# Per-slot completion semaphores for the transposing loads of the FFN phase, with the waits of the Tensor and Vector engines rewritten to match

A Trainium2 kernel in raw Bass, reviewed for correctness before it was run.

## The reference

~~~python
import numpy as np
import jax
import jax.numpy as jnp
def _softmax(x, axis=-1):
    return jax.nn.softmax(x, axis=axis)
def _gelu(x):
    return jax.nn.gelu(x, approximate=True)
def _silu(x):
    return jax.nn.silu(x)
def _sigmoid(x):
    return jax.nn.sigmoid(x)
def _layernorm(x, axis=-1, eps=1e-05):
    m = jnp.mean(x, axis=axis, keepdims=True)
    v = jnp.var(x, axis=axis, keepdims=True)
    return (x - m) / jnp.sqrt(v + eps)
def _scatter_add(tgt, idx, src, axis=0):
    return tgt.at[idx].add(src)
def _segment_sum(src, seg, n):
    return jax.ops.segment_sum(src, seg, n)
kernel_name = 'mk_xattn_ffn_d1_seqx_r4_dc12c7'
def setup_inputs(seed: int=0):
    np.random.seed(seed)
    _w = jnp.asarray
    def _rec_inputs():
        import jax
        import jax.numpy as jnp
        _rk = jax.random.key(seed)
        x = -0.0003929 + 0.9999 * jax.random.normal(jax.random.fold_in(_rk, 1), (16, 256, 512), jnp.float32)
        _lenS = 256 - jax.random.randint(jax.random.fold_in(_rk, 7), (16,), 0, max(1, 256 // 4) + 1, jnp.int32)
        _lenS2 = 256 - jax.random.randint(jax.random.fold_in(_rk, 8), (16,), 0, max(1, 256 // 4) + 1, jnp.int32)
        _ctx_2048P = jax.random.normal(jax.random.fold_in(_rk, 11), (16, 16, 512), jnp.float32)
        _ctx_2048c = jax.random.dirichlet(jax.random.fold_in(_rk, 511), 0.3 * jnp.ones((16,), jnp.float32), (16, 256))
        _ctx_2048t = jnp.einsum('bsk,bkd->bsd', _ctx_2048c, _ctx_2048P)
        _ctx_2048t = _ctx_2048t * jax.lax.rsqrt(jnp.mean(jnp.square(_ctx_2048t)) + 1e-12) * 0.953939
        ctx_2048 = 2.81802e-05 + 1.00001 * (_ctx_2048t + 0.3 * jax.random.normal(jax.random.fold_in(_rk, 611), (16, 256, 512), jnp.float32))
        return (x, ctx_2048)
    x, ctx_2048 = _rec_inputs()
    def _L0_xattn_setup():
        import jax, jax.numpy as jnp
        import numpy as np
        B, S, D = (8, 256, 512)
        H, HD = (16, 128)
        key = jax.random.key(seed)
        ks = jax.random.split(key, 6)
        fan_in = 1.0 / np.sqrt(D)
        return {'inputs_q': jax.random.normal(ks[0], (B, S, D), jnp.float32), 'inputs_kv': jax.random.normal(ks[1], (B, S, D), jnp.float32), 'Wq': jax.random.normal(ks[2], (D, H * HD), jnp.float32) * fan_in, 'Wk': jax.random.normal(ks[3], (D, H * HD), jnp.float32) * fan_in, 'Wv': jax.random.normal(ks[4], (D, H * HD), jnp.float32) * fan_in, 'Wo': jax.random.normal(ks[5], (H * HD, D), jnp.float32) * (1.0 / np.sqrt(H * HD))}
    _L0_xattn_all = _L0_xattn_setup()
    _L0_xattn_in = {k: v for k, v in _L0_xattn_all.items() if k in ('Wq', 'Wk', 'Wv', 'Wo')}
    del _L0_xattn_all
    def _L0_ffn_setup():
        import jax, jax.numpy as jnp
        import numpy as np
        BLOCK = 32
        SCALE_EMAX = 127.0
        def _quantize_elem(x, ebits, mfrac, max_norm):
            ax = jnp.abs(x)
            priv = jnp.floor(jnp.log2(jnp.where(ax == 0, 1.0, ax)))
            min_exp = float(-2 ** (ebits - 1) + 2)
            priv = jnp.maximum(priv, min_exp)
            scale = jnp.exp2(priv - mfrac)
            q = jnp.round(x / scale) * scale
            return jnp.clip(q, -max_norm, max_norm)
        def _quantize_mx(x, ebits, mfrac, emax_elem, max_norm):
            shp = x.shape
            xb = x.reshape(shp[:-1] + (shp[-1] // BLOCK, BLOCK))
            amax = jnp.max(jnp.abs(xb), axis=-1, keepdims=True)
            sexp = jnp.floor(jnp.log2(jnp.where(amax == 0, 1.0, amax))) - emax_elem
            sexp = jnp.clip(sexp, -SCALE_EMAX, SCALE_EMAX)
            scale = jnp.exp2(sexp)
            q = _quantize_elem(xb / scale, ebits, mfrac, max_norm) * scale
            return q.reshape(shp)
        def _q_act(x):
            return _quantize_mx(x, 2, 3.0, 2.0, 7.5)
        def _q_w(w):
            return _quantize_mx(w, 2, 1.0, 2.0, 6.0)
        def _mx_linear(x, w):
            return jnp.einsum('bsh,oh->bso', _q_act(x), _q_w(w))
        key = jax.random.key(seed)
        k1, k2, k3, k4 = jax.random.split(key, 4)
        B, S, H, I = (1, 1024, 512, 2048)
        x = jax.random.normal(k1, (B, S, H), dtype=jnp.float32)
        w_gate = jax.random.normal(k2, (I, H), dtype=jnp.float32) * 0.02
        w_up = jax.random.normal(k3, (I, H), dtype=jnp.float32) * 0.02
        w_down = jax.random.normal(k4, (H, I), dtype=jnp.float32) * 0.02
        return {'x': x, 'w_gate': w_gate, 'w_up': w_up, 'w_down': w_down}
    _L0_ffn_all = _L0_ffn_setup()
    _L0_ffn_in = {k: v for k, v in _L0_ffn_all.items() if k in ('w_gate', 'w_up', 'w_down')}
    del _L0_ffn_all
    return {'x': x, 'ctx_2048': ctx_2048, 'L0_xattn_Wq': _L0_xattn_in['Wq'], 'L0_xattn_Wk': _L0_xattn_in['Wk'], 'L0_xattn_Wv': _L0_xattn_in['Wv'], 'L0_xattn_Wo': _L0_xattn_in['Wo'], 'L0_ffn_w_gate': _L0_ffn_in['w_gate'], 'L0_ffn_w_up': _L0_ffn_in['w_up'], 'L0_ffn_w_down': _L0_ffn_in['w_down']}
def reference(x, ctx_2048, L0_xattn_Wq, L0_xattn_Wk, L0_xattn_Wv, L0_xattn_Wo, L0_ffn_w_gate, L0_ffn_w_up, L0_ffn_w_down):
    import jax
    import jax.numpy as jnp
    def _L0_xattn_ref(inputs_q, inputs_kv, Wq, Wk, Wv, Wo):
        import jax, jax.numpy as jnp
        import numpy as np
        B, S, D = (8, 256, 512)
        H, HD = (16, 128)
        b, sq, _ = inputs_q.shape
        skv = inputs_kv.shape[1]
        q = (inputs_q @ Wq).reshape(b, sq, H, HD) * (1.0 / np.sqrt(HD))
        k = (inputs_kv @ Wk).reshape(b, skv, H, HD)
        v = (inputs_kv @ Wv).reshape(b, skv, H, HD)
        scores = jnp.einsum('bqhd,bkhd->bhqk', q, k)
        attn = jax.nn.softmax(scores, axis=-1)
        ctx = jnp.einsum('bhqk,bkhd->bqhd', attn, v).reshape(b, sq, H * HD)
        return ctx @ Wo
    def _L0_ffn_ref(x, w_gate, w_up, w_down):
        import jax, jax.numpy as jnp
        import numpy as np
        BLOCK = 32
        SCALE_EMAX = 127.0
        def _quantize_elem(x, ebits, mfrac, max_norm):
            ax = jnp.abs(x)
            priv = jnp.floor(jnp.log2(jnp.where(ax == 0, 1.0, ax)))
            min_exp = float(-2 ** (ebits - 1) + 2)
            priv = jnp.maximum(priv, min_exp)
            scale = jnp.exp2(priv - mfrac)
            q = jnp.round(x / scale) * scale
            return jnp.clip(q, -max_norm, max_norm)
        def _quantize_mx(x, ebits, mfrac, emax_elem, max_norm):
            shp = x.shape
            xb = x.reshape(shp[:-1] + (shp[-1] // BLOCK, BLOCK))
            amax = jnp.max(jnp.abs(xb), axis=-1, keepdims=True)
            sexp = jnp.floor(jnp.log2(jnp.where(amax == 0, 1.0, amax))) - emax_elem
            sexp = jnp.clip(sexp, -SCALE_EMAX, SCALE_EMAX)
            scale = jnp.exp2(sexp)
            q = _quantize_elem(xb / scale, ebits, mfrac, max_norm) * scale
            return q.reshape(shp)
        def _q_act(x):
            return _quantize_mx(x, 2, 3.0, 2.0, 7.5)
        def _q_w(w):
            return _quantize_mx(w, 2, 1.0, 2.0, 6.0)
        def _mx_linear(x, w):
            return jnp.einsum('bsh,oh->bso', _q_act(x), _q_w(w))
        gate = _mx_linear(x, w_gate)
        up = _mx_linear(x, w_up)
        inter = jax.nn.silu(gate) * up
        return _mx_linear(inter, w_down)
    x = x + _L0_xattn_ref(_layernorm(x, axis=-1), ctx_2048, L0_xattn_Wq, L0_xattn_Wk, L0_xattn_Wv, L0_xattn_Wo)
    x = x + _L0_ffn_ref(_layernorm(x, axis=-1), L0_ffn_w_gate, L0_ffn_w_up, L0_ffn_w_down)
    return x
_drawn_inputs = setup_inputs
def setup_inputs(seed=0):
    import zlib
    import numpy as np
    out = dict(_drawn_inputs(seed))
    spreads = {}
    factors = {}
    for name, (base, spread) in spreads.items():
        noise = np.random.default_rng([zlib.crc32(name.encode()), seed]).standard_normal(out[name].shape)
        drawn = base * np.exp(spread * noise) if base else spread * noise
        out[name] = jnp.asarray(drawn.astype(out[name].dtype))
    for name, factor in factors.items():
        out[name] = (out[name] * factor).astype(out[name].dtype)
    return out
~~~

## The kernel before

This version failed with a semaphore race:

~~~text
SemaphoreRace: SP (I-435) increments semaphore 184:xqT_loaded from 16 to 32 and is not ordered after PE (I-12650)'s wait for it >= 16, which can be met by SP (I-427) (incremented it to 16) and also by this update: on hardware the wait may pass after either.
~~~

Parts that the change does not touch are left out, as marked.

~~~python
import numpy as np
import concourse.bass as bass
from concourse import mybir
from contextlib import ExitStack
F32 = mybir.dt.float32
F16 = mybir.dt.float16
BF16 = mybir.dt.bfloat16
FP8 = mybir.dt.float8e4
I32 = mybir.dt.int32
ALU = mybir.AluOpType
ACT = mybir.ActivationFunctionType
AX_X = mybir.AxisListType.X
P = 128
B, S, D, H, HD, I = 16, 256, 512, 16, 128, 2048
BLOCK = 32
NBLK = D // BLOCK
KC = D // P
QUAD = 4
NQ = B * H // QUAD
QPB = H // QUAD
ROWS = S // QPB
TILES = B * S // P
CHUNKS = I // 512
FFN_TILES = 48
FFN_FROM, FFN_TO = QPB, QPB + FFN_TILES
PAIRS = 2 * TILES
WCHUNK = 8192
PIECE = 1024
PIECES = WCHUNK // PIECE
SLOTS = 4
EARLY = PIECES - QUAD
QK_AT, V_AT, O_AT = (0, 3, 4, 7), (1, 5), (2, 6)
X_SCALE, W_SCALE, V_SCALE, P_SCALE, C_SCALE = 8.0, 128.0, 8.0, 4096.0, 16.0
QK_OUT = HD ** -0.25 / (X_SCALE * W_SCALE)
V_OUT = V_SCALE / (X_SCALE * W_SCALE)
C_OUT = C_SCALE / (P_SCALE * V_SCALE)
O_OUT = 1.0 / (C_SCALE * W_SCALE)
EXP_MASK = 0x7F800000
TINY = 2.0 ** -100
PARTS = ((0, 0), (0, 1), (1, 0))
def build(nc, xq, kvt, wattn, wffn, xtok, out):
    xqs = nc.dram_tensor("x_scratch", (TILES, P, D), BF16, kind="Internal").ap()
    wqs = nc.dram_tensor("ffn_scratch", (FFN_TILES, P, 4 * P), BF16, kind="Internal").ap()
    ctx = ExitStack()
    with ctx:
        def sb(name, cols, dt, rows=P):
            return ctx.enter_context(nc.sbuf_tensor(name, [rows, cols], dt))
        def bank(name):
            return ctx.enter_context(nc.psum_tensor(name, [P, 512], F32))
        def sem(name):
            return ctx.enter_context(nc.semaphore(name))
# ... lines 52 to 105 left out
        inter = carve(4 * 512)
        iq = carve(4 * 512, BF16)
        iqT = carve(8 * 512, BF16)
        i8 = carve(4 * 512, FP8)
        xqT = carve(2 * D, BF16)
        dsum = carve(2 * D)
        i_amax, i_pow, i_inv = [sb(f"inner_{a}", 32, F32)[:, :] for a in ("amax", "pow", "inv")]
        i_scale = sb("inner_scale", 32, BF16)[:, :]
        FW = 2 * 2 * WCHUNK
        fw = wall[:, FW:FW + FFN_TILES * 512].bitcast(BF16)
        bS, bQK, bC, bV, bPT, bO, bX, bW = [bank(n) for n in
                                            ("b_s", "b_qk", "b_c", "b_v", "b_pt", "b_o", "b_x", "b_w")]
        pW = bPT[:, 0:256].bitcast(BF16)
        o_bank = [bO, bW]
        gate = [bPT, bQK]
        up = [bX, bV]
        first_bank = [bX, bW]
        names = """waited ident_ready zeroed first_x_loaded first_kv_loaded
            first_stats first_aggr first_step first_rstd first_xn first_tr first_hi first_kv_hi first_lo
            stage_loaded0 stage_loaded1 stage_loaded2 stage_loaded3 piece_hi piece_lo_even piece_lo_odd
            x_loaded kv_loaded stats_done aggr_done rstd_step rstd_done xn_ready x_tr x_hi x_lo kv_hi kv_lo
            s_done max_done exp_done sum_scaled rec_done
            qk_done qk_hi qk_lo c_done c_hi c_lo v_done v_hi v_lo p_hi p_lo pt_loaded o_done o_added
            acc_loaded x1_stored
            ffn_loaded ffn_amax ffn_pow ffn_scale ffn_inv ffn_y ffn_exp ffn_magic ffn_add ffn_sub ffn_clip ffn_q
            ffn_tr ffn_moved ffn_stored gate_up_resident down_resident
            t_stats t_aggr t_step t_rstd t_xn x_amax_done x_pow_done x_scale_done x_inv_done x_round x_clip x_q
            xq_stored xqT_loaded
            gu_done silu_done inner_done i_amax_done i_pow_done i_inv_done i_scale_done i_round_a i_round_b i_clip i_q
            iqT_loaded down_done d_moved out_stored"""
        sm = {n: sem(n) for n in names.split()}
        sm["first_loaded"] = [sem(f"first_loaded{pc}") for pc in range(PIECES)]
        block = ctx.enter_context(nc.Block())
        def wait_apart(eng, name, value):
            eng.wait_ge(sm[name], value)
            eng.sem_inc(sm["waited"], 1)
        def par_tile(buf, n):
            return buf[:, bass.ds((n & 4) * 512, 2048)].rearrange("p (t c h f) -> p t c h f", t=2, c=KC, h=2)
        def prep_slot(buf, m, part):
            v = buf[:, :].rearrange("p (u c h z f) -> p u z h c f", u=4, c=KC, h=2, z=2)
            return v[:, bass.ds((m >> 1) & 3, 1), bass.ds(m & 1, 1), part, :, :].rearrange("p u z c f -> p (u z c) f")
        def attn_w(n, part, off, size):
            return wall[:, bass.ds((n & 3) * (2 * WCHUNK) + part * WCHUNK + off, size)]
        def piece(chunk, pc, part):
            return wall[:, bass.ds(chunk * (2 * WCHUNK) + part * WCHUNK + pc * PIECE, PIECE)]
        def wait_split(eng, chunk, pc):
            eng.wait_ge(sm["piece_lo_odd" if pc % 2 else "piece_lo_even"], chunk * (PIECES // 2) + pc // 2 + 1)
        def staged(chunk, pc):
            if isinstance(chunk, int) and chunk == 0:
                return first_stage[:, pc * PIECE:(pc + 1) * PIECE]
            return stages[pc % SLOTS]
        def first_slot(buf, tile_, part):
            return buf[:, tile_ * 1024:(tile_ + 1) * 1024].rearrange("p (c h f) -> p h c f", c=KC, h=2)[:, part]
        def first_kv(m):
            return first_kv_rows[:, m * KC * ROWS:(m + 1) * KC * ROWS].rearrange("p (c f) -> p c f", c=KC)
        def half(buf, part, size=512):
            return buf[:, part * size:(part + 1) * size]
# ... lines 163 to 170 left out
        def _(eng):
# ... lines 172 to 194 left out
            def store_ffn(w):
                eng.wait_ge(sm["ffn_moved"], w + 1)
                eng.dma_start(wqs[bass.ds(w, 1), :, :].rearrange("g p f -> p (g f)"), wt[:, :]
                              ).then_inc(sm["ffn_stored"], 16)
            def ffn_quad(n, store=True, load=True):
                for k in range(QUAD):
                    transpose_p(4 * n + k, k % 2)
                    if store and k == 0:
                        store_ffn(n - FFN_FROM - 1)
                    if load and k == 1:
                        w = n - FFN_FROM
                        eng.wait_ge(sm["ffn_y"], w + 1)
                        load_ffn(w + 1)
            for n in range(QPB):
                for k in range(QUAD):
                    transpose_p(4 * n + k, k % 2)
                    for g in (EARLY + PIECES * n + 2 * k, EARLY + PIECES * n + 2 * k + 1):
                        if PIECES <= g < QPB * PIECES - SLOTS:
                            reload(g)
            load_ffn(0)
            ffn_quad(FFN_FROM, store=False)
            with eng.Fori(FFN_FROM + 1, FFN_TO - 1) as n:
                ffn_quad(n)
            ffn_quad(FFN_TO - 1, load=False)
            ffn_quad(FFN_TO, load=False)
            with eng.Fori(FFN_TO + 1, NQ - 4) as n:
                ffn_quad(n, store=False, load=False)
            for n in range(NQ - 4, NQ):
                ffn_quad(n, store=False, load=False)
            def load_x_tile(t, at):
                if not isinstance(t, int) or t >= 2:
                    wait_apart(eng, "gu_done", 4 * (t - 1))
                wait_apart(eng, "xq_stored", 16 * (t + 1))
                eng.dma_start_transpose(half(xqT, at).rearrange("p (c f) -> p c f", c=KC),
                                        xqs[bass.ds(t, 1), :, :].rearrange("g p f -> p (g f)")
                                        ).then_inc(sm["xqT_loaded"], 16)
            def transpose_inner(v, at):
                wait_apart(eng, "i_q", v + 1)
                if not isinstance(v, int) or v >= 4:
                    wait_apart(eng, "down_done", v - 3)
                eng.dma_start_transpose(half(iqT, at, 1024).rearrange("p (j f) -> p j f", j=8),
                                        half(iq, at % 2, 1024)).then_inc(sm["iqT_loaded"], 16)
            def tile(t, at, more=True):
                if more:
                    load_x_tile(t + 1, 1 - at)
                for h in range(2):
                    transpose_inner(2 * t + h, 2 * at + h)
            load_x_tile(0, 0)
            transpose_p(4 * NQ, 0)
            tile(0, 0)
            tile(1, 1)
            with eng.Fori(1, TILES // 2 - 1) as m:
                for a in range(2):
                    tile(2 * m + a, a)
            tile(TILES - 2, 0)
            tile(TILES - 1, 1, more=False)
        @block.gpsimd
        def _(eng):
            eng.memset(ident[:, :], 0.0).then_inc(sm["ident_ready"], 1)
            eng.memset(identb[:, :], 0.0).then_inc(sm["ident_ready"], 1)
            eng.memset(powers[:, 0:1], -0.5).then_inc(sm["ident_ready"], 1)
            eng.memset(powers[:, 1:2], 1e-5).then_inc(sm["ident_ready"], 1)
            eng.wait_ge(sm["ident_ready"], 4)
            for m in (ident, identb):
                eng.affine_select(out=m[:, :], in_=m[:, :], compare_op=ALU.not_equal, fill=1.0, base=0,
                                  pattern=[[-1, P]], channel_multiplier=1).then_inc(sm["ident_ready"], 1)
            for z in (qk, probT, vbuf):
                eng.memset(z[:, :].bitcast(F32), 0.0).then_inc(sm["zeroed"], 1)
            def load_x(r):
# ... lines 264 to 286 left out
            def prep(r):
                rstd(ROWS, 1, "aggr_done", "rstd_step", "rstd_done", r)
                wait_apart(eng, "xn_ready", r + 1)
                load_x(r + 1)
                split = 0 if not isinstance(r, int) or r >= QPB else QUAD // 2 if r == QPB - 1 else QUAD
                for k in range(QUAD):
                    if k == 2:
# ... lines 294 to 321 left out
            def x_round(t, j):
                wait_apart(eng, "x_inv_done", t + 1)
                if not isinstance(t, int) or t > 0:
                    wait_apart(eng, "x_clip", t)
                eng.tensor_tensor(by_block(x8), by_block(half(xn, j)), spread(x_inv), ALU.mult, saturate=False
                                  ).then_inc(sm["x_round"], 1)
            def x_rescale(t):
# ... lines 329 to 332 left out
                eng.dma_start(xqs[bass.ds(t, 1), :, :].rearrange("g p f -> p (g f)"), xq_b
                              ).then_inc(sm["xq_stored"], 16)
            def store_x1(b, slot):
                wait_apart(eng, "o_added", 2 * (b + 1))
                eng.dma_start(out[bass.ds(2 * b, 2), :, :].rearrange("t p d -> p t d"), slot
                              ).then_inc(sm["x1_stored"], 16)
            def batch(s, ffn=False, more=True, prepare=True):
                slot = acc[:, bass.ds((s & 1) * 2 * D, 2 * D)].rearrange("p (t d) -> p t d", t=2)
                first_s = isinstance(s, int) and s == 0
                for q in range(QPB):
# ... lines 343 to 347 left out
                    if q == 0 and not first_s:
                        store_x1(s - 1, slot)
                        if not isinstance(s, int) or s > 1:
                            x_rescale(2 * s - 3)
                    if q == 1 and not first_s:
# ... lines 353 to 371 left out
            batch(0)
            batch(1, ffn=True)
            with eng.Fori(2, 13) as s:
                batch(s, ffn=True)
            with eng.Fori(13, 15) as s:
                batch(s)
            batch(B - 1, more=False, prepare=False)
            x_rescale(2 * B - 3)
            store_x1(B - 1, acc[:, 0:2 * D].rearrange("p (t d) -> p t d", t=2))
            def round_b(v, h):
                wait_apart(eng, "i_inv_done", v + 1)
                if not isinstance(v, int) or v >= 2:
                    wait_apart(eng, "i_clip", v - 1)
                eng.tensor_tensor(by_block(half(i8, 2 * h + 1)), by_block(half(inter, 2 * h + 1)),
                                  spread(i_inv[:, NBLK:2 * NBLK]), ALU.mult, saturate=False
                                  ).then_inc(sm["i_round_b"], 1)
            def rescale(v, h):
                wait_apart(eng, "i_clip", v + 1)
                wait_apart(eng, "i_scale_done", v + 1)
                q = half(iq, h, 1024)
                eng.tensor_tensor(by_block(q), by_block(q), spread(i_scale), ALU.mult).then_inc(sm["i_q"], 1)
            def add_out(t, at):
                wait_apart(eng, "d_moved", t + 1)
                eng.dma_start(out[bass.ds(t, 1), :, :].rearrange("g p f -> p (g f)"), half(dsum, at),
                              accum_op=ALU.add).then_inc(sm["out_stored"], 16)
            def tile(t, at, out_=True, last_batch=False):
                for h in range(2):
                    v = 2 * t + h
                    if not (isinstance(v, int) and v == 0):
                        rescale(v - 1, 1 - h)
                    round_b(v, h)
                    if last_batch and v == 1:
                        tile_rstd(B - 1)
                    if last_batch and v == 3:
                        x_round(TILES - 2, 0)
                    if last_batch and v == 5:
                        x_rescale(TILES - 2)
                        x_round(TILES - 1, 1)
                    if last_batch and v == 7:
                        x_rescale(TILES - 1)
                if out_:
                    add_out(t - 2, at)
            tile(0, 0, out_=False, last_batch=True)
            tile(1, 1, out_=False, last_batch=True)
            eng.wait_ge(sm["x1_stored"], 16 * B)
            tile(2, 0, last_batch=True)
            tile(3, 1, last_batch=True)
            with eng.Fori(2, TILES // 2) as m:
                for a in range(2):
                    tile(2 * m + a, a)
            rescale(PAIRS - 1, 1)
            add_out(TILES - 2, 0)
            add_out(TILES - 1, 1)
            eng.wait_ge(sm["out_stored"], 16 * TILES)
        @block.scalar
        def _(eng):
# ... lines 428 to 443 left out
            def kv_prep(m):
                hi(prep_slot(kvT, m + QPB, 0), kvrow[:, :].rearrange("p (c f) -> p c f", c=KC), X_SCALE,
                   "kv_loaded", 16 * (m + 1), "kv_hi")
            def quad(n, front=True, split=0, ffn=False, prepare=True):
                for k in range(QUAD):
                    i = 4 * n + k
                    if front or k == 0:
                        eng.wait_ge(sm["max_done"], i + 1)
                        eng.wait_ge(sm["p_lo"], i)
# ... lines 453 to 455 left out
                        last.then_inc(sm["exp_done"], 1)
                        if not isinstance(n, int) or i >= 2:
                            eng.wait_ge(sm["pt_loaded"], 16 * (i - 1))
                        eng.wait_ge(sm["rec_done"], i + 1)
# ... lines 460 to 462 left out
                    if front:
                        hi(half(qk, 0), bQK[:, :], QK_OUT, "qk_done", i + 1, "qk_hi")
                    if front or k < 2:
                        hi(half(cbuf, 2 * ((k + 2) % 4), 256), bC[:, 0:256], C_OUT, "c_done", i + 1, "c_hi")
                    if front:
# ... lines 468 to 472 left out
                    if ffn and k == 0:
                        w = n - FFN_FROM - 1
                        eng.wait_ge(sm["ffn_tr"], w + 1)
                        if not isinstance(w, int) or w > 0:
                            eng.wait_ge(sm["ffn_stored"], 16 * w)
                        eng.activation(wt[:, :], pW, ACT.Copy).then_inc(sm["ffn_moved"], 1)
# ... lines 479 to 516 left out
            for n in range(NQ - 4, NQ - 1):
                quad(n, prepare=False)
            eng.wait_ge(sm["ffn_stored"], 16 * FFN_TILES)
            load_resident(0, 32, NQ - 1, "gate_up_resident")
            quad(NQ - 1, prepare=False)
            load_resident(32, FFN_TILES, NQ, "down_resident")
            quad(NQ, front=False, prepare=False)
            def move_down(t, at):
                eng.wait_ge(sm["down_done"], 2 * t + 2)
                if not isinstance(t, int) or t >= 2:
                    eng.wait_ge(sm["out_stored"], 16 * (t - 1))
                eng.activation(half(dsum, at), o_bank[at][:, :], ACT.Copy).then_inc(sm["d_moved"], 1)
            def scale(v):
                eng.wait_ge(sm["i_pow_done"], v + 1)
                if not isinstance(v, int) or v > 0:
                    eng.wait_ge(sm["i_q"], v)
                eng.activation(i_scale, i_pow, ACT.Copy, scale=16.0).then_inc(sm["i_scale_done"], 1)
            def tile(t, at, begun=0, out_=True):
                for h in range(2):
                    for k in (2 * h, 2 * h + 1):
                        if k >= begun:
                            silu(t, k)
                    if out_ and h == 0:
                        move_down(t - 2, at)
                    scale(2 * t + h)
            tile(0, 0, begun=2, out_=False)
            tile(1, 1, out_=False)
            tile(2, 0)
            tile(3, 1)
            with eng.Fori(2, TILES // 2) as m:
                for a in range(2):
                    tile(2 * m + a, a)
            move_down(TILES - 2, 0)
            move_down(TILES - 1, 1)
        @block.vector
        def _(eng):
# ... lines 553 to 579 left out
            def ffn_scales(w):
                eng.wait_ge(sm["ffn_loaded"], 16 * (w + 1))
                eng.tensor_reduce(wa[:, :], by_block(wsrc[:, :]), AX_X, ALU.max, apply_absolute_value=True
                                  ).then_inc(sm["ffn_amax"], 1)
                scales(wa[:, :], wp[:, :], ws[:, :], wi[:, :], w, 0.25, "ffn_amax", "ffn_pow", "ffn_scale", "ffn_inv",
# ... lines 585 to 606 left out
            def inner(t, k):
                v = 2 * t + k // 2
                eng.wait_ge(sm["silu_done"], 4 * t + k + 1)
                if not isinstance(t, int) or v >= 2:
                    eng.wait_ge(sm["i_round_b"], v - 1)
                eng.tensor_tensor(half(inter, k), up[k % 2][:, :], half(sil, k % 2), ALU.mult
# ... lines 613 to 622 left out
            def x1_apply(b, j):
                t = 2 * b + j
                eng.wait_ge(sm["t_rstd"], b + 1)
                if not isinstance(b, int) or b > 0:
                    wait_apart(eng, "x_round", t - 1)
                eng.tensor_scalar(half(xn, j), acc[:, bass.ds(((b + 1) & 1) * (2 * D) + j * D, D)],
                                  tmv[:, 2 * j:2 * j + 1], trs[:, j:j + 1], ALU.subtract, ALU.mult
                                  ).then_inc(sm["t_xn"], 1)
            def x_reduce(t, j):
                eng.wait_ge(sm["t_xn"], t + 1)
                eng.tensor_reduce(x_amax, by_block(half(xn, j)), AX_X, ALU.max, apply_absolute_value=True
                                  ).then_inc(sm["x_amax_done"], 1)
            def x_scales(t):
                if not isinstance(t, int) or t > 0:
                    wait_apart(eng, "x_q", t)
                powers_of(x_amax, x_pow, "x_amax_done", t, "x_pow_done")
                inverse_of(x_pow, x_inv, "x_pow_done", t, "x_inv_done")
                eng.tensor_scalar(x_scale, x_pow, 16.0, None, ALU.mult).then_inc(sm["x_scale_done"], 1)
            def x_clip(t):
                eng.wait_ge(sm["x_round"], t + 1)
                if not isinstance(t, int) or t > 0:
                    wait_apart(eng, "xq_stored", 16 * t)
                eng.tensor_scalar(xq_b, x8, 7.5 / 64, -7.5 / 64, ALU.min, ALU.max).then_inc(sm["x_clip"], 1)
            def powers_of(amax, pw, ready, m, done):
# ... lines 647 to 653 left out
            def x1_step(b, q, k):
# ... lines 655 to 669 left out
                if q == 4 and k == 3:
                    x_clip(2 * b + 1)
            def quad(n, front=True, split=0, ffn=False, prepare=True, s=0, q=0):
                w = n - FFN_FROM
                ends = q == QPB
                for k in range(QUAD):
                    i = 4 * n + k
                    if front or k == 0:
                        eng.wait_ge(sm["s_done"], i + 1)
                        eng.tensor_reduce(nmax[:, :], bS[:, :].rearrange("p (q f) -> p q f", q=2), AX_X, ALU.max,
                                          negate=True).then_inc(sm["max_done"], 1)
                    if front or k == 0:
                        eng.wait_ge(sm["exp_done"], i + 1)
                        eng.tensor_scalar(rsum[:, :], rsum[:, :], 1.0 / P_SCALE, None, ALU.mult
# ... lines 684 to 692 left out
                    if front:
                        lo(half(qk, 1), bQK[:, :], half(qk, 0), QK_OUT, "qk_hi", i + 1, "qk_lo")
                    if front or k < 2:
                        at = 2 * ((k + 2) % 4)
                        lo(half(cbuf, at + 1, 256), bC[:, 0:256], half(cbuf, at, 256), C_OUT, "c_hi", i + 1, "c_lo")
# ... lines 698 to 714 left out
                    if ends and k >= 2:
# ... lines 716 to 719 left out
                        eng.scalar_tensor_tensor(out=a, in0=o_bank[k % 2][:, :], scalar=O_OUT, in1=a, op0=ALU.mult,
                                                 op1=ALU.add).then_inc(sm["o_added"], 1)
                    if q and (not isinstance(s, int) or s > 0):
                        x1_step(s - 1, q, k)
                    if k < split:
# ... lines 725 to 744 left out
                split_piece(0, pc)
            quad(0, split=QUAD)
            with eng.Fori(1, QPB - 1) as n:
                quad(n, split=QUAD)
            quad(QPB - 1, split=QUAD // 2)
            quad(FFN_FROM, ffn=True, s=0, q=QPB)
            for q in range(1, QPB + 1):
                quad(QPB + q, ffn=True, s=1, q=q)
            with eng.Fori(2, FFN_TILES // QPB) as s:
                for q in range(1, QPB + 1):
                    quad(QPB * s + q, ffn=True, s=s, q=q)
            for n in range(FFN_TILES + 1, NQ + 1):
                s = (n - 1) // QPB
                quad(n, front=(n < NQ), ffn=(n < FFN_TO), prepare=(n < NQ - 4), s=s, q=n - QPB * s)
            def reduce(v, h):
                eng.wait_ge(sm["inner_done"], 2 * v + 2)
                eng.tensor_reduce(i_amax, by_block(half(inter, h, 1024)), AX_X, ALU.max, apply_absolute_value=True
                                  ).then_inc(sm["i_amax_done"], 1)
            def scales(v):
                if not isinstance(v, int) or v > 0:
                    wait_apart(eng, "i_scale_done", v)
                powers_of(i_amax, i_pow, "i_amax_done", v, "i_pow_done")
                inverse_of(i_pow, i_inv, "i_pow_done", v, "i_inv_done")
            def round_a(v, h):
                wait_apart(eng, "i_inv_done", v + 1)
                eng.tensor_tensor(by_block(half(i8, 2 * h)), by_block(half(inter, 2 * h)), spread(i_inv[:, 0:NBLK]),
                                  ALU.mult, saturate=False).then_inc(sm["i_round_a"], 1)
            def clip(v, h):
                eng.wait_ge(sm["i_round_a"], v + 1)
                wait_apart(eng, "i_round_b", v + 1)
                if not isinstance(v, int) or v >= 2:
                    wait_apart(eng, "iqT_loaded", 16 * (v - 1))
                eng.tensor_scalar(half(iq, h, 1024), half(i8, h, 1024), 7.5 / 64, -7.5 / 64, ALU.min, ALU.max
                                  ).then_inc(sm["i_clip"], 1)
            def tile(t, begun=0, last_batch=False):
                for h in range(2):
                    v = 2 * t + h
                    if 2 * h >= begun:
                        inner(t, 2 * h)
                    if not (isinstance(v, int) and v == 0):
                        clip(v - 1, 1 - h)
                    if 2 * h >= begun:
                        inner(t, 2 * h + 1)
                    reduce(v, h)
                    scales(v)
                    round_a(v, h)
                    if last_batch and v == 1:
                        for k in (2, 3):
                            x1_step(B - 1, 1, k)
                    if last_batch and v == 2:
                        x1_step(B - 1, 2, 2)
                    if last_batch and v == 3:
                        x1_step(B - 1, 2, 3)
                    if last_batch and v == 4:
                        x1_step(B - 1, 3, 2)
                    if last_batch and v == 5:
                        x1_step(B - 1, 3, 3)
                    if last_batch and v == 6:
                        x1_step(B - 1, 4, 3)
            tile(0, begun=2, last_batch=True)
            for t in range(1, 4):
                tile(t, last_batch=True)
            with eng.Fori(4, TILES) as t:
                tile(t)
            clip(PAIRS - 1, 1)
        @block.tensor
        def _(eng):
            eng.wait_ge(sm["ident_ready"], 6)
            eng.wait_ge(sm["zeroed"], 3)
            def product(out, pairs):
                for a, (l, r) in enumerate(pairs):
                    last = eng.matmul(out, l, r, start=(a == 0), stop=(a == len(pairs) - 1))
                return last
            def x_transpose(m):
                eng.wait_ge(sm["xn_ready"], m + 1)
                wait_apart(eng, "x_lo", m)
                for c in range(KC):
                    last = eng.transpose(bX[:, c * ROWS:(c + 1) * ROWS], xnorm[:, c * P:(c + 1) * P],
                                         ident[0:ROWS, 0:ROWS])
                last.then_inc(sm["x_tr"], 1)
            def ffn_rhs(tile0, c):
                return (fw[:, tile0 * 512:(tile0 + 4) * 512]
                        .rearrange("p (r c f) -> p r c f", r=4, c=4)[:, :, c, :])
            def gate_up(t, k, at):
                u = 4 * t + k
                if k == 0:
                    eng.wait_ge(sm["xqT_loaded"], 16 * (t + 1))
                if not isinstance(t, int) or u >= 2:
                    eng.wait_ge(sm["inner_done"], u - 1)
                for first, dst in ((0, gate), (16, up)):
                    last = product(dst[k % 2][:, :], [
                        (half(xqT, at)[:, c * P:(c + 1) * P], ffn_rhs(first + 4 * k, c)) for c in range(KC)])
                last.then_inc(sm["gu_done"], 1)
            def scores(i):
                eng.wait_ge(sm["qk_lo"], i)
                eng.wait_ge(sm["exp_done"], i)
                for q in range(2):
                    last = product(half(bS, q, 256), [
                        (qk[:, a * 512 + q * P:a * 512 + (q + 1) * P], qk[:, b * 512 + 256:b * 512 + 512])
                        for a, b in PARTS])
                last.then_inc(sm["s_done"], 1)
            def context(i, k):
                eng.wait_ge(sm["pt_loaded"], 16 * i)
                eng.wait_ge(sm["c_lo"], i)
                eng.wait_ge(sm["v_lo"], min(i, 4 * NQ) if isinstance(i, int) else i)
                pair, hh = (1 if k < 2 else 0), k % 2
                last = product(bC[:, 0:256].rearrange("p (q f) -> p q f", q=2), [
                    (vbuf[:, ((pair * 2 + kt) * 2 + a) * 256 + hh * P:((pair * 2 + kt) * 2 + a) * 256 + (hh + 1) * P],
                     probT[:, :].rearrange("p (q a t f) -> p q a t f", q=2, a=2, t=2)[:, :, b, kt, :])
                    for kt in range(2) for a, b in PARTS])
                last.then_inc(sm["c_done"], 1)
            def project(n, k, batch, place, fresh=False):
                if place == 1 and k < 2 and (not isinstance(batch, int) or batch > 0):
                    eng.wait_ge(sm["o_added"], 2 * batch - 1 + k)
                if fresh and k % 2 == 0:
# ... lines 860 to 867 left out
                last.then_inc(sm["o_done"], 1)
            def quad(n, fresh=False, ffn=False, prepare=True):
                q = n % QPB if isinstance(n, int) else None
                quad_at(n, (n + QPB - 1) // QPB - 1, q, fresh, ffn, prepare)
            def quad_at(n, batch, place, fresh=False, ffn=False, prepare=True):
                xb, kb = par_tile(xT, n), par_tile(kvT, n)
                for k in range(QUAD):
# ... lines 875 to 892 left out
                    if ffn and k == 0:
                        w = n - FFN_FROM - 1
                        eng.wait_ge(sm["ffn_q"], w + 1)
                        if not isinstance(w, int) or w > 0:
                            eng.wait_ge(sm["ffn_moved"], w)
                        for c in range(4):
# ... lines 899 to 905 left out
                eng.wait_ge(sm["first_xn"], tile_ + 1)
                for c in range(KC):
                    last = eng.transpose(first_bank[tile_][:, c * P:(c + 1) * P],
                                         first_norm[:, tile_ * D + c * P:tile_ * D + (c + 1) * P], ident[:, :])
                last.then_inc(sm["first_tr"], 1)
            def ready(n):
                eng.wait_ge(sm["x_lo"], n)
                eng.wait_ge(sm["kv_lo"], n)
            eng.wait_ge(sm["first_lo"], QPB + 2)
            quad(0, fresh=True)
            for n in range(1, QPB):
                ready(n)
                quad(n, fresh=True)
            ready(FFN_FROM)
            quad(FFN_FROM)
            for q in range(1, QPB + 1):
                ready(FFN_FROM + q)
                quad(FFN_FROM + q, ffn=True)
            with eng.Fori(2, FFN_TO // QPB) as s:
                for q in range(1, QPB + 1):
                    ready(QPB * s + q)
                    quad_at(QPB * s + q, s, q % QPB, ffn=True)
            for n in range(FFN_TO + 1, NQ):
                if n < NQ - 4:
                    ready(n)
                quad(n, prepare=(n < NQ - 4))
            def down(t, at, h):
                eng.wait_ge(sm["iqT_loaded"], 16 * (2 * t + h + 1))
                if h == 0 and (not isinstance(t, int) or t >= 2):
                    eng.wait_ge(sm["d_moved"], t - 1)
                for k in range(2):
                    for c in range(4):
                        from_ = (at * 2 + h) * 1024 + k * 512 + c * P
                        last = eng.matmul(o_bank[at][:, :], iqT[:, from_:from_ + P], ffn_rhs(32 + 4 * (2 * h + k), c),
                                          start=(h == 0 and k == 0 and c == 0), stop=(h == 1 and k == 1 and c == 3))
                last.then_inc(sm["down_done"], 1)
            i = 4 * NQ
            scores(i)
            context(i, 0)
            project(NQ, 0, B - 1, 0)
            project(NQ, 1, B - 1, 0)
            eng.wait_ge(sm["gate_up_resident"], 16)
            eng.wait_ge(sm["ffn_moved"], FFN_TILES)
            eng.wait_ge(sm["x_lo"], NQ - 4)
            gate_up(0, 0, 0)
            gate_up(0, 1, 0)
            context(i + 1, 1)
            eng.wait_ge(sm["c_lo"], i + 2)
            project(NQ, 2, B - 1, 0)
            project(NQ, 3, B - 1, 0)
            def tile(t, at, begun=0):
                for h in range(2):
                    for k in (2 * h, 2 * h + 1):
                        if k >= begun:
                            gate_up(t, k, at)
                    if not isinstance(t, int) or t - 2 + h >= 0:
                        down(t - 2 + h, (at + h) % 2, 1 - h)
            tile(0, 0, begun=2)
            eng.wait_ge(sm["down_resident"], 16)
            eng.wait_ge(sm["o_added"], 2 * B)
            tile(1, 1)
            tile(2, 0)
            tile(3, 1)
            with eng.Fori(2, TILES // 2) as m:
                for a in range(2):
                    tile(2 * m + a, a)
            down(TILES - 2, 0, 1)
            down(TILES - 1, 1, 0)
            down(TILES - 1, 1, 1)
def kernel(x, ctx_2048, L0_xattn_Wq, L0_xattn_Wk, L0_xattn_Wv, L0_xattn_Wo,
           L0_ffn_w_gate, L0_ffn_w_up, L0_ffn_w_down):
    import concourse.bacc as bacc
    from concourse.bass_utils import run_bass_kernel_spmd
    x, kv = np.asarray(x), np.asarray(ctx_2048)
# ... lines 980 to 994 left out
    arrays = {"xq": xq, "kvt": kvt, "wattn": wattn, "wffn": wffn, "xtok": xtok}
    nc = bacc.Bacc("TRN2", target_bir_lowering=False, num_devices=1)
    args = []
    for name, a in arrays.items():
        arrays[name] = a = np.ascontiguousarray(a)
        args.append(nc.dram_tensor(name, a.shape, mybir.dt.from_np(a.dtype), kind="ExternalInput").ap())
    out = nc.dram_tensor("out", (TILES, P, D), F32, kind="ExternalOutput").ap()
# ... lines 1002 to 1005 left out
~~~

## The change

The change gives each in-flight transpose slot its own semaphore: two for the halves of `xqT` and four for the quarters of `iqT`. A wait can then be met only by the load that filled that slot. Thresholds become `8 * (t - at) + 16`, which counts the loads of one slot. The Vector engine's tile loop is unrolled by two so that the slot's parity is a Python constant.

~~~diff
--- before.py
+++ after.py
@@ -129,11 +129,11 @@
             acc_loaded x1_stored
             ffn_loaded ffn_amax ffn_pow ffn_scale ffn_inv ffn_y ffn_exp ffn_magic ffn_add ffn_sub ffn_clip ffn_q
             ffn_tr ffn_moved ffn_stored gate_up_resident down_resident
             t_stats t_aggr t_step t_rstd t_xn x_amax_done x_pow_done x_scale_done x_inv_done x_round x_clip x_q
-            xq_stored xqT_loaded
+            xq_stored xqT_loaded0 xqT_loaded1
             gu_done silu_done inner_done i_amax_done i_pow_done i_inv_done i_scale_done i_round_a i_round_b i_clip i_q
-            iqT_loaded down_done d_moved out_stored"""
+            iqT_loaded0 iqT_loaded1 iqT_loaded2 iqT_loaded3 down_done d_moved out_stored"""
         sm = {n: sem(n) for n in names.split()}
         sm["first_loaded"] = [sem(f"first_loaded{pc}") for pc in range(PIECES)]
         block = ctx.enter_context(nc.Block())
         def wait_apart(eng, name, value):
@@ -226,15 +226,15 @@
                     wait_apart(eng, "gu_done", 4 * (t - 1))
                 wait_apart(eng, "xq_stored", 16 * (t + 1))
                 eng.dma_start_transpose(half(xqT, at).rearrange("p (c f) -> p c f", c=KC),
                                         xqs[bass.ds(t, 1), :, :].rearrange("g p f -> p (g f)")
-                                        ).then_inc(sm["xqT_loaded"], 16)
+                                        ).then_inc(sm[f"xqT_loaded{at}"], 16)
             def transpose_inner(v, at):
                 wait_apart(eng, "i_q", v + 1)
                 if not isinstance(v, int) or v >= 4:
                     wait_apart(eng, "down_done", v - 3)
                 eng.dma_start_transpose(half(iqT, at, 1024).rearrange("p (j f) -> p j f", j=8),
-                                        half(iq, at % 2, 1024)).then_inc(sm["iqT_loaded"], 16)
+                                        half(iq, at % 2, 1024)).then_inc(sm[f"iqT_loaded{at}"], 16)
             def tile(t, at, more=True):
                 if more:
                     load_x_tile(t + 1, 1 - at)
                 for h in range(2):
@@ -768,22 +768,25 @@
             def round_a(v, h):
                 wait_apart(eng, "i_inv_done", v + 1)
                 eng.tensor_tensor(by_block(half(i8, 2 * h)), by_block(half(inter, 2 * h)), spread(i_inv[:, 0:NBLK]),
                                   ALU.mult, saturate=False).then_inc(sm["i_round_a"], 1)
-            def clip(v, h):
+            def clip(t, at, h):
+                v = 2 * t + h
                 eng.wait_ge(sm["i_round_a"], v + 1)
                 wait_apart(eng, "i_round_b", v + 1)
-                if not isinstance(v, int) or v >= 2:
-                    wait_apart(eng, "iqT_loaded", 16 * (v - 1))
+                if not isinstance(t, int) or t >= 1:
+                    wait_apart(eng, f"iqT_loaded{2 * (1 - at) + h}", 8 * (t - 1 - (1 - at)) + 16)
                 eng.tensor_scalar(half(iq, h, 1024), half(i8, h, 1024), 7.5 / 64, -7.5 / 64, ALU.min, ALU.max
                                   ).then_inc(sm["i_clip"], 1)
-            def tile(t, begun=0, last_batch=False):
+            def tile(t, at, begun=0, last_batch=False):
                 for h in range(2):
                     v = 2 * t + h
                     if 2 * h >= begun:
                         inner(t, 2 * h)
-                    if not (isinstance(v, int) and v == 0):
-                        clip(v - 1, 1 - h)
+                    if h == 1:
+                        clip(t, at, 0)
+                    elif not (isinstance(t, int) and t == 0):
+                        clip(t - 1, 1 - at, 1)
                     if 2 * h >= begun:
                         inner(t, 2 * h + 1)
                     reduce(v, h)
                     scales(v)
@@ -800,14 +803,15 @@
                     if last_batch and v == 5:
                         x1_step(B - 1, 3, 3)
                     if last_batch and v == 6:
                         x1_step(B - 1, 4, 3)
-            tile(0, begun=2, last_batch=True)
+            tile(0, 0, begun=2, last_batch=True)
             for t in range(1, 4):
-                tile(t, last_batch=True)
-            with eng.Fori(4, TILES) as t:
-                tile(t)
-            clip(PAIRS - 1, 1)
+                tile(t, t % 2, last_batch=True)
+            with eng.Fori(2, TILES // 2) as m:
+                for a in range(2):
+                    tile(2 * m + a, a)
+            clip(TILES - 1, 1, 1)
         @block.tensor
         def _(eng):
             eng.wait_ge(sm["ident_ready"], 6)
             eng.wait_ge(sm["zeroed"], 3)
@@ -827,9 +831,9 @@
                         .rearrange("p (r c f) -> p r c f", r=4, c=4)[:, :, c, :])
             def gate_up(t, k, at):
                 u = 4 * t + k
                 if k == 0:
-                    eng.wait_ge(sm["xqT_loaded"], 16 * (t + 1))
+                    eng.wait_ge(sm[f"xqT_loaded{at}"], 8 * (t - at) + 16)
                 if not isinstance(t, int) or u >= 2:
                     eng.wait_ge(sm["inner_done"], u - 1)
                 for first, dst in ((0, gate), (16, up)):
                     last = product(dst[k % 2][:, :], [
@@ -929,9 +933,9 @@
                 if n < NQ - 4:
                     ready(n)
                 quad(n, prepare=(n < NQ - 4))
             def down(t, at, h):
-                eng.wait_ge(sm["iqT_loaded"], 16 * (2 * t + h + 1))
+                eng.wait_ge(sm[f"iqT_loaded{2 * at + h}"], 8 * (t - at) + 16)
                 if h == 0 and (not isinstance(t, int) or t >= 2):
                     eng.wait_ge(sm["d_moved"], t - 1)
                 for k in range(2):
                     for c in range(4):
~~~

## The check

The check is the build for the chip, then a run in the instruction-level simulator with its race detector on. The run must end, and the outputs must be finite and agree with the reference within bounds. The ways it can end:

A. it passes
B. a data race: two accesses to the same memory (SBUF, PSUM or DRAM) that nothing orders, a PSUM bank conflict among them
C. a semaphore race: a wait that different increments can meet, or an increment or clear that is not ordered with a wait and can change what the wait sees
D. deadlock or hang: instructions wait on each other for ever, whether the build finds the cycle, the simulator stops, or the run times out
E. NaN or inf turns up in an output or on the way
F. wrong values: finite, but they differ from the reference by more than the check allows
G. a read of memory that was never written or still holds another tile's data, or an access out of bounds
H. the build refuses the kernel: no space, an operand or instruction that the hardware rules do not allow, or a check of the builder such as low-precision accumulation
I. the chip stops the program with an error

## The review, before the run

**`xqT_loaded0/1`.** SP increments `xqT_loaded{at}` once for every second tile, and PE waits for `8 * (t - at) + 16`. That gives 16 for t=0 and t=1, 32 for t=2 and t=3, and 256 for t=30 and t=31, which is 16 loads of 16 per slot. The next load of a slot, t+2, waits for `gu_done` ≥ 4(t+1). All of `gate_up(t)` is then finished, so PE's earlier wait on that slot is ordered first. Safe.

**`iqT_loaded0..3`.** Pair v=2t+h uses slot 2·at+h = v mod 4.
- PE's call `down(t - 2 + h, (at + h) % 2, 1 - h)` gives `down(t-2, at, 1)` and `down(t-1, 1-at, 0)`, so the parities match. In the loop the thresholds come to 16m and 16m+16a, which are right.
- The next increment of slot v is transpose v+4, held by `wait_apart(eng, "down_done", v - 3)`. That places it after `down` number v.

**Vector `clip`.** It overwrites the half of `iq` that transpose v-2 read, and waits on slot `2 * (1 - at) + h` for `8 * (t - 1 - (1 - at)) + 16`. For t=1 this is 16 on slots 0 and 1; for t=2 it is 16 on slots 2 and 3. The next increment there is transpose v+2. It needs `i_q` ≥ v+3, hence `i_clip` ≥ v+3, hence a later `clip` on the same engine. Safe.

**Loop rewrite.** `Fori(2, TILES // 2)` with two tiles per trip covers t=4 to 31. The final `clip(TILES - 1, 1, 1)` is pair 63. The order of `inner`, `clip`, `reduce`, `scales` and `round_a` is unchanged.

**Semaphore budget.** Four names are added. The old `xqT_loaded` was number 184, with 23 allocated after it counting the eight `first_loaded`. The last becomes about 211, below 256.

**`xq_stored`.** `x_clip(t)` waits for store t-1 before store t can be made, so the increments are ordered among themselves. `x1_stored` is awaited in the visible tail at its full total, `16 * B`. Both safe.

**`out_stored`, untouched and the least trustworthy.** `add_out(t)` issues an accumulating DMA from `dsum` slot `at`, incrementing one shared semaphore. The scalar engine reuses the slot after `eng.wait_ge(sm["out_stored"], 16 * (t - 1))`, which is meant to say that store t-2 has landed.

With numbers:
- Scalar `tile(4)` runs `move_down(2, 0)` and waits for ≥ 16, intending `add_out(0)`.
- GPSIMD issues `add_out(0)` at the end of `tile(2)` and `add_out(1)` at the end of `tile(3)`.
- `add_out(1)` waits only for `d_moved` ≥ 2, which is `move_down(1)`. That call has t<2 and no `out_stored` wait.
- Before it in program order, `round_b(7)` reaches back to `silu(3, 3)`, and `rescale(6)` needs `scale(6)`. Both are in scalar `tile(3)`.
- Nothing reaches scalar `tile(4)`, where the wait stands, and no one observes the completion of `add_out(0)` before `add_out(1)` is issued.

The increment 16→32 is therefore not ordered after the wait for ≥ 16, and either DMA can meet that wait. In general `move_down(t-1)` proves only store t-3, so stores t-2 and t-1 can both be outstanding at the wait for 16(t-1). This is the shape of the reported `xqT_loaded` race. The Trainium skill's "DMA: Bandwidth & Descriptors" page says that DMAs from one queue do not complete in order and that each in-flight slot needs its own semaphore. The earlier run stopped at tile 1's load, before `out_stored` was first awaited at tile 4, so it cleared nothing here.

**Other.** Banks `gate`, `up` and `o_bank` keep their guards (`inner_done`, `d_moved`). Layouts, dtypes and numerics are not changed. The carved buffers' overlap with attention buffers is not visible, which leaves a small chance of a data race.

Chances: A 0.11, B 0.04, C 0.78, D 0.02, E 0.01, F 0.02, G 0.01, H 0.01, I 0.00.

Forecast: C

## The result

The version failed with a semaphore race.

~~~text
SemaphoreRace: Activation (I-2913) waits for semaphore $203 out_stored >= 16, which can be met by Pool (I-1713) (incremented it to 16) and also by Pool (I-1744) (incremented it to 32): on hardware the wait may pass after either.
~~~

## The repair

A later version passed the same check. Against the failing version:

~~~diff
--- before.py
+++ after.py
@@ -126,19 +126,19 @@
             x_loaded kv_loaded stats_done aggr_done rstd_step rstd_done xn_ready x_tr x_hi x_lo kv_hi kv_lo
             s_done max_done exp_done sum_scaled rec_done
             qk_done qk_hi qk_lo c_done c_hi c_lo v_done v_hi v_lo p_hi p_lo pt_loaded o_done o_added
             acc_loaded x1_stored
             ffn_loaded ffn_amax ffn_pow ffn_scale ffn_inv ffn_y ffn_exp ffn_magic ffn_add ffn_sub ffn_clip ffn_q
             ffn_tr ffn_moved ffn_stored gate_up_resident down_resident
             t_stats t_aggr t_step t_rstd t_xn x_amax_done x_pow_done x_scale_done x_inv_done x_round x_clip x_q
             xq_stored xqT_loaded0 xqT_loaded1
             gu_done silu_done inner_done i_amax_done i_pow_done i_inv_done i_scale_done i_round_a i_round_b i_clip i_q
-            iqT_loaded0 iqT_loaded1 iqT_loaded2 iqT_loaded3 down_done d_moved out_stored"""
+            iqT_loaded0 iqT_loaded1 iqT_loaded2 iqT_loaded3 down_done d_moved out_stored0 out_stored1"""
         sm = {n: sem(n) for n in names.split()}
         sm["first_loaded"] = [sem(f"first_loaded{pc}") for pc in range(PIECES)]
         block = ctx.enter_context(nc.Block())
         def wait_apart(eng, name, value):
             eng.wait_ge(sm[name], value)
             eng.sem_inc(sm["waited"], 1)
         def par_tile(buf, n):
             return buf[:, bass.ds((n & 4) * 512, 2048)].rearrange("p (t c h f) -> p t c h f", t=2, c=KC, h=2)
         def prep_slot(buf, m, part):
@@ -387,19 +387,19 @@
                                   ).then_inc(sm["i_round_b"], 1)
             def rescale(v, h):
                 wait_apart(eng, "i_clip", v + 1)
                 wait_apart(eng, "i_scale_done", v + 1)
                 q = half(iq, h, 1024)
                 eng.tensor_tensor(by_block(q), by_block(q), spread(i_scale), ALU.mult).then_inc(sm["i_q"], 1)
             def add_out(t, at):
                 wait_apart(eng, "d_moved", t + 1)
                 eng.dma_start(out[bass.ds(t, 1), :, :].rearrange("g p f -> p (g f)"), half(dsum, at),
-                              accum_op=ALU.add).then_inc(sm["out_stored"], 16)
+                              accum_op=ALU.add).then_inc(sm[f"out_stored{at}"], 16)
             def tile(t, at, out_=True, last_batch=False):
                 for h in range(2):
                     v = 2 * t + h
                     if not (isinstance(v, int) and v == 0):
                         rescale(v - 1, 1 - h)
                     round_b(v, h)
                     if last_batch and v == 1:
                         tile_rstd(B - 1)
                     if last_batch and v == 3:
@@ -416,19 +416,20 @@
             eng.wait_ge(sm["x1_stored"], 16 * B)
             tile(2, 0, last_batch=True)
             tile(3, 1, last_batch=True)
             with eng.Fori(2, TILES // 2) as m:
                 for a in range(2):
                     tile(2 * m + a, a)
             rescale(PAIRS - 1, 1)
             add_out(TILES - 2, 0)
             add_out(TILES - 1, 1)
-            eng.wait_ge(sm["out_stored"], 16 * TILES)
+            for at in range(2):
+                eng.wait_ge(sm[f"out_stored{at}"], 8 * TILES)
         @block.scalar
         def _(eng):
             def hi(dst, src, scale, ready, value, done):
                 eng.wait_ge(sm[ready], value)
                 eng.activation(dst, src, ACT.Copy, scale=scale).then_inc(sm[done], 1)
             def split_piece(chunk, pc):
                 if isinstance(chunk, int) and chunk == 0:
                     eng.wait_ge(sm["first_loaded"][pc], 16)
                 else:
@@ -518,19 +519,19 @@
                 quad(n, prepare=False)
             eng.wait_ge(sm["ffn_stored"], 16 * FFN_TILES)
             load_resident(0, 32, NQ - 1, "gate_up_resident")
             quad(NQ - 1, prepare=False)
             load_resident(32, FFN_TILES, NQ, "down_resident")
             quad(NQ, front=False, prepare=False)
             def move_down(t, at):
                 eng.wait_ge(sm["down_done"], 2 * t + 2)
                 if not isinstance(t, int) or t >= 2:
-                    eng.wait_ge(sm["out_stored"], 16 * (t - 1))
+                    eng.wait_ge(sm[f"out_stored{at}"], 8 * (t - at))
                 eng.activation(half(dsum, at), o_bank[at][:, :], ACT.Copy).then_inc(sm["d_moved"], 1)
             def scale(v):
                 eng.wait_ge(sm["i_pow_done"], v + 1)
                 if not isinstance(v, int) or v > 0:
                     eng.wait_ge(sm["i_q"], v)
                 eng.activation(i_scale, i_pow, ACT.Copy, scale=16.0).then_inc(sm["i_scale_done"], 1)
             def tile(t, at, begun=0, out_=True):
                 for h in range(2):
                     for k in (2 * h, 2 * h + 1):
~~~

## Why

The fault is in lines that the change did not touch. Every accumulating store of the FFN phase raises one semaphore: `accum_op=ALU.add).then_inc(sm["out_stored"], 16)`, issued by GPSIMD in `add_out(t, at)`. The Scalar engine uses that semaphore to learn that a half of `dsum` is free again. In `move_down(t, at)` it runs `eng.wait_ge(sm["out_stored"], 16 * (t - 1))` and then writes `half(dsum, at)`.

**Which wait it was.** The threshold 16 occurs only for t=2. Scalar's `tile(t, at)` calls `move_down(t - 2, at)`, so this is `tile(4, 0)`, the first half of the first trip of `Fori(2, TILES // 2)`. The wait is meant to say that `add_out(0, 0)` has finished with `dsum` half 0.

**Which increments they were.** Only `add_out` raises `out_stored`. GPSIMD first calls it at the end of `tile(2, 0)`, as `add_out(0, 0)`, and next at the end of `tile(3, 1)`, as `add_out(1, 1)`. These are the increments to 16 (I-1713) and to 32 (I-1744) in the message.

**Why both can meet it.** `add_out(1, 1)` waits for `d_moved` ≥ 2, which means `move_down(1, 1)`. That call stands in Scalar's `tile(3, 1)`, before the wait in `tile(4, 0)`, and it skips the `out_stored` wait because t < 2. So the second store can be issued before Scalar reaches its wait for 16. Nothing makes the second store wait for the completion of the first. A count of 16 therefore need not come from the first store alone.

The pattern holds for later tiles. The wait in `move_down(t)` stands for store t-2, while store t-1 waits on `d_moved` for `move_down(t-1)`, not for `move_down(t)`.

**The repair.** It splits the semaphore by slot.
- `then_inc(sm[f"out_stored{at}"], 16)` gives each half of `dsum` its own count.
- `eng.wait_ge(sm[f"out_stored{at}"], 8 * (t - at))` counts the stores of that half: 16 for t=2 and t=3, 32 for t=4 and t=5.

The next increment of slot `at` after that wait is `add_out(t, at)`. It waits for `d_moved` ≥ t+1, which comes only from the copy that follows the wait in `move_down(t, at)`. So at most one store per semaphore can be outstanding when Scalar waits. This cures the fault, because the count now proves that the store reading that half is complete.

The two name-list entries and the final loop over `8 * TILES` follow from the split. Each slot gets 16 stores of 16, or 256. The old final wait for `16 * TILES` was not at fault, since only all 32 stores together reach 512.

**What has nothing to do with it.** The change under review (`xqT_loaded0/1`, `iqT_loaded0` to `iqT_loaded3`, the new `clip` and Vector's loop unrolled by two) stays as it was in the version that passes. Those lines neither caused the fault nor needed correction. The earlier run had stopped on `xqT_loaded`, at the second increment of that semaphore, before the first `out_stored` wait could be reached. The race reported first hid this one.

**Not settled.** No run shows wrong numbers from this race, since the tool stopped first. Part of `x_rescale`, which GPSIMD runs before `add_out(1, 1)`, is left out above; the message itself shows that nothing there supplies the order.

## On a chip

Yes, it can do harm: the 16 increments of a DMA come from engines that finish independently, so a count of 16 can be a mixture of two stores, and Scalar may then overwrite a half of `dsum` that the older store is still reading, which would put a later tile's values into `out`. This rests on the code and on the Trainium skill's page "DMA: Bandwidth & Descriptors", which reports stale reads of freshly landed data, observed on trn2 in one test program, when two DMAs in flight shared a semaphore. How often it would happen in this kernel was not run.

## The review in hindsight

The review was right in letter, semaphore and instruction. The deciding step was to look past the changed lines for the same shape elsewhere. It asked of `add_out` what held the second store back, and found that `add_out(1)` "waits only for `d_moved` ≥ 2, which is `move_down(1)`. That call has t<2 and no `out_stored` wait."

It then checked whether another path reached Scalar's `tile(4)`, through `round_b(7)` and `rescale(6)`, and found both ending in `tile(3)`. The tool named the same wait for 16 and the same two increments.

It also used the earlier failure correctly: a run stopped at `xqT_loaded` "cleared nothing here". Its semaphore count fits the tool, too. With old `xqT_loaded` at 184, `out_stored` 15 names after it and four names added in between, `out_stored` falls on 203, the number in the message. Its verdict that the new `xqT` and `iqT` thresholds were sound is borne out by the repair, which keeps them unchanged.

## What to carry to other kernels

When a shared DMA semaphore is split because two transfers in flight could meet one wait, search the kernel for every other semaphore that a double-buffered DMA raises. For each, ask whether the next DMA on it can be issued before the wait for the previous one has passed. If so, and either transfer can meet that wait, one cure is to give each slot its own semaphore, make the wait count that slot's transfers alone, and check that the slot's next transfer cannot be issued before that wait has passed. A run that stops at the first race says nothing about waits reached later.
